# A change to a kernel

A Trainium2 kernel in Tile for eight cores. Each change is traced through the code before it is run; then its result is given, and at the end why.

## The inputs

From the reference program:

~~~python
kernel_name = 'mk_seq_postln_d1_jaxref_r8_69b791'
~~~

The reference program's inputs, by name, type and shape, before any split over the cores:

~~~text
L0_attn_x: bfloat16 [1, 1024, 256]
L0_attn_wq: bfloat16 [256, 256]
L0_attn_wk: bfloat16 [256, 64]
L0_attn_wv: bfloat16 [256, 64]
L0_attn_wo: bfloat16 [256, 256]
L0_ffn_router_weight: bfloat16 [16, 256]
L0_ffn_router_bias: bfloat16 [16]
L0_ffn_gate_up_proj: bfloat16 [16, 256, 512]
L0_ffn_gate_up_proj_bias: bfloat16 [16, 512]
L0_ffn_down_proj: bfloat16 [16, 256, 256]
L0_ffn_down_proj_bias: bfloat16 [16, 256]
~~~

## The kernel

This version passes the check below.

~~~python
import numpy as np
import ml_dtypes
from concourse import bass, mybir
from concourse.libnrt import PhysicalAddress, get_dma_mask_from_physical, logical_to_physical_core_id
F32 = mybir.dt.float32
BF16 = mybir.dt.bfloat16
ALU = mybir.AluOpType
ACTF = mybir.ActivationFunctionType
AX = mybir.AxisListType
ENG = mybir.EngineType
NEG = -30000.0
EPS = 1e-5
def input_shard_spec():
    return {}
def _tables():
    bf = ml_dtypes.bfloat16
    inv = 1.0 / 10000.0 ** (np.arange(0, 8, 2) / 8.0)
    pos = np.arange(192)[None, :] * inv[np.arange(8) % 4][:, None]
    cos, sin = np.cos(pos), np.sin(pos)
    ssin = sin.copy()
    ssin[:4] *= -1.0
    s = 1.0 / np.sqrt(8.0)
    tq = np.concatenate([cos, sin, cos, -ssin], 0)[:, 64:] * s
    tk = np.concatenate([cos, sin, ssin, cos], 0)
    tab = np.tile(np.concatenate([tq, tk], 1), (4, 1)).astype(np.float32)
    ident = np.eye(128).astype(bf)
    m = np.arange(32)
    band = lambda q, k: np.where((k >= q) & (k <= q + 64), 0.0, NEG)
    kk = np.concatenate([np.arange(32), np.arange(64, 96)])
    parts = np.zeros((8, 32, 640))
    parts[:, :, 0:128] = np.tile(np.eye(32), (1, 4))
    parts[:, :, 128:192] = band(m[:, None], kk[None, :])
    for hf in range(2):
        parts[:, :, 192 + 128 * hf : 320 + 128 * hf] = band(m[:, None] + 32 * hf, np.arange(128)[None, :])
    parts[0, 0, 448:480] = NEG
    parts[0, 1, 480:512] = NEG
    parts[:, 0, 576:640] = 1.0
    parts[:, 1, 576:608] = 1.0
    masks = np.tile(parts, (1, 4, 1)).reshape(8 * 128, 640)
    sel = np.zeros((8, 32, 4, 128))
    for r in range(4):
        sel[:, r, r] = 1.0
    sel[0, 4, :, 0:64] = NEG
    sel = np.tile(sel.reshape(8, 32, 512), (1, 4, 1)).reshape(8 * 128, 512)
    dcol = np.zeros((32, 16))
    dcol[0:16] = np.eye(16)
    dcol[16] = 1.0
    dcol = np.tile(dcol, (4, 1))
    return tab, np.concatenate([ident, dcol], 1).astype(bf), masks.astype(bf), sel.astype(bf)
def kernel(tc, ins, outs):
    nc = tc.nc
    x, wq, wk, wv, wo = (ins["L0_attn_" + n] for n in ("x", "wq", "wk", "wv", "wo"))
    rw, rb, gup, gub, dnp, dnb = (
        ins["L0_ffn_" + n]
        for n in ("router_weight", "router_bias", "gate_up_proj", "gate_up_proj_bias", "down_proj", "down_proj_bias")
    )
    out = outs[0]
    tab_d, ident_d, masks_d, sel_d = (
        nc.inline_tensor(a, name=n) for a, n in zip(_tables(), ("ropetab", "identtab", "masktab", "seltab"))
    )
    xf = x[0]
    pid_sp = nc.sync.partition_id()
    with (
        tc.sbuf_pool(name="one", bufs=1) as one,
        tc.sbuf_pool(name="rot", bufs=3) as rot,
        tc.psum_pool(name="ps", bufs=1) as ps,
    ):
        def bank(tag, shape, dtype, name):
            return ps.tile(shape, dtype, name=name, tag=tag)
        recv = one.tile([128, 8, 256], BF16, name="recv")
        mine = one.tile([128, 256], BF16, name="mine")
        cc_cm = tc.collective(replica_groups=[list(range(8))], shared_outs=[recv[:]], sems=1)
        cc = cc_cm.__enter__()
        ms = tc.manual_schedule(engines={ENG.PE, ENG.Activation, ENG.DVE, ENG.SP, ENG.Pool})
        ms.__enter__()
        def T(shape, dtype, name):
            return one.tile(shape, dtype, name=name)
        x_own = T([128, 256], BF16, "x_own")
        x_halo = T([64, 256], BF16, "x_halo")
        wq_s = T([128, 2, 256], BF16, "wq_s")
        wk_s = T([128, 2, 64], BF16, "wk_s")
        wv_s = T([128, 2, 64], BF16, "wv_s")
        idn = T([128, 144], BF16, "idn")
        ident, dcol = idn[:, 0:128], idn[:, 128:144]
        tabq = T([128, 128], F32, "tabq")
        tabk = T([128, 192], F32, "tabk")
        msk = T([128, 640], BF16, "msk")
        sel = T([128, 4, 128], BF16, "sel")
        wo_s = T([128, 2, 256], BF16, "wo_s")
        rw_s = T([16, 256], BF16, "rw_s")
        gub_s = T([128, 512], BF16, "gub_s")
        dnb_s = T([16, 256], BF16, "dnb_s")
        rb_s = T([1, 16], BF16, "rb_s")
        nc.scalar.dma_start(out=wq_s[:], in_=wq.rearrange("(k p) n -> p k n", p=128))
        nc.scalar.dma_start(out=idn[:], in_=ident_d[:, :])
        nc.scalar.dma_start(out=wk_s[:], in_=wk.rearrange("(k p) n -> p k n", p=128))
        nc.scalar.preload_act_table_set("natural_log_exp_and_others")
        nc.sync.dma_start(out=x_own[:], in_=xf[bass.ds(pid_sp * 128, 128), :])
        nc.sync.dma_start(out=x_halo[:], in_=xf[bass.ds((pid_sp * 128 + 960) % 1024, 64), :])
        nc.gpsimd.dma_start(out=tabq[:], in_=tab_d[:, 0:128])
        nc.gpsimd.dma_start(out=tabk[:], in_=tab_d[:, 128:320])
        nc.gpsimd.dma_start(out=wv_s[:], in_=wv.rearrange("(k p) n -> p k n", p=128))
        nc.sync.dma_start(out=msk[:], in_=masks_d[bass.ds(pid_sp * 128, 128), :])
        nc.sync.dma_start(out=sel[:], in_=sel_d[bass.ds(pid_sp * 128, 128), :].rearrange("p (r k) -> p r k", r=4))
        nc.gpsimd.dma_start(out=wo_s[:], in_=wo.rearrange("(k p) n -> p k n", p=128))
        nc.gpsimd.dma_start(out=rw_s[:], in_=rw[:, :])
        nc.gpsimd.dma_start(out=dnb_s[:], in_=dnb[:, :])
        nc.gpsimd.dma_start(out=rb_s[:], in_=rb[:].unsqueeze(0))
        scr = T([128, 512], BF16, "scr")
        nc.vector.memset(scr[:], 0.0)
        GRP = {(i, j): (i, 0, 4) for i in range(2) for j in range(4)}
        NM = {g: T([128, g[2] - g[1], 32], BF16, "NM%d%d" % g[:2]) for g in sorted(set(GRP.values()))}
        for t in NM.values():
            nc.vector.memset(t[:], 0.0)
            nc.vector.memset(t[0:64, :, 4:5], 1.0)
        eps_t = T([128, 1], F32, "eps_t")
        nc.vector.memset(eps_t[:], EPS)
        one_r = T([1, 128], BF16, "one_r")
        nc.vector.memset(one_r[:], 1.0)
        nc.vector.memset(gub_s[:], 0.0)
        nc.vector.memset(gub_s[:].rearrange("p (n two) -> p n two", two=2)[:, :, 1:2], 1.0)
        Va = T([128, 2, 8, 32], BF16, "Va")
        nc.gpsimd.memset(Va[:], 1.0)
        gu_t, dn_t = [], []
        for e in range(0, 16, 2):
            g = T([128, 2, 2, 512], BF16, f"gu{e}")
            d = T([128, 2, 2, 256], BF16, f"dn{e}")
            gu_t.append(g)
            dn_t.append(d)
            nc.sync.dma_start(out=g[:], in_=gup[e : e + 2].rearrange("e (p k) n -> p e k n", p=128))
            if e == 2:
                for b in range(4):
                    nc.sync.dma_start(out=gub_s[32 * b : 32 * b + 16, :], in_=gub[:, :])
            nc.sync.dma_start(out=d[:], in_=dnp[e : e + 2].rearrange("e (c p) n -> p e c n", p=128))
        def warm(dst, n, start=True):
            for _ in range(n):
                nc.tensor.matmul(
                    dst, scr[:, 0:128], scr[:, 0 : dst.shape[-1]], start=start, stop=True, skip_group_check=True
                )
        wm = bank("H", [128, 512], F32, "wm")
        warm(wm[:], 6)
        Wq4 = T([128, 2, 2, 4, 4, 4, 8], BF16, "Wq4")
        wq_v = wq_s[:].rearrange("p k (i j r d) -> p (k i) r j d", i=2, j=4, d=8)
        Wq4v = Wq4[:].rearrange("p k i r j s d -> p (k i) r j s d")
        Wk4 = T([128, 2, 8, 4, 8], BF16, "Wk4")
        wk_v = wk_s[:].rearrange("p k (g d) -> p (k g) d", d=8)
        Wk4v = Wk4[:].rearrange("p k g s d -> p (k g) s d")
        for s in range(4):
            nc.vector.tensor_copy(Wq4v[:, :, :, :, s, :], wq_v)
        nc.vector.tensor_copy(Wk4v[:, :, 0:2, :], wk_v.unsqueeze(2).to_broadcast([128, 16, 2, 8]))
        nc.vector.tensor_copy(Wk4v[:, :, 2:4, 0:4], wk_v[:, :, 4:8].unsqueeze(2).to_broadcast([128, 16, 2, 4]))
        nc.vector.tensor_copy(Wk4v[:, :, 2:4, 4:8], wk_v[:, :, 0:4].unsqueeze(2).to_broadcast([128, 16, 2, 4]))
        xo_p = bank("G", [128, 2, 128], BF16, "xo_p")
        for kc in range(2):
            nc.tensor.transpose(xo_p[:, kc, :], x_own[:, kc * 128 : kc * 128 + 128], ident)
        xT = T([128, 2, 192], BF16, "xT")
        xTo = T([128, 2, 128], BF16, "xTo")
        xTh = T([128, 2, 64], BF16, "xTh")
        nc.vector.tensor_copy(xTo[:], xo_p[:])
        nc.scalar.copy(xT[:, :, 64:192], xTo[:])
        xh_p = bank("F", [128, 2, 64], BF16, "xh_p")
        for kc in range(2):
            nc.tensor.transpose(xh_p[:, kc, :], x_halo[:, kc * 128 : kc * 128 + 128], ident[0:64, 0:64])
        nc.vector.tensor_copy(xTh[:], xh_p[:])
        nc.scalar.copy(xT[:, :, 0:64], xTh[:])
        identT, mq, hk = msk[:, 0:128], msk[:, 128:192], msk[:, 576:640]
        mt = msk[:, 192:448].rearrange("p (h k) -> p h k", h=2)
        hq = msk[:, 448:576]
        pj = [slice(32 * j, 32 * j + 32) for j in range(4)]
        sq, sqt, st = {}, {}, {}
        def sq_masks(i, js, tags):
            for j, tg in zip(js, tags):
                sqt[i, j] = bank(tg, [128, 512], F32, "sq")
                sq[i, j] = sqt[i, j][:, 0:384].rearrange("p (r k) -> p r k", r=4)
            for j in js:
                nc.tensor.matmul(
                    sq[i, j].rearrange("p r (t k) -> p r t k", k=32)[:, :, 0::2, :], identT[pj[j], :],
                    mq[pj[j], :].rearrange("p (t k) -> p t k", t=2).unsqueeze(1).to_broadcast([32, 4, 2, 32]),
                    start=True, stop=False, skip_group_check=True,
                )
            for j in js:
                p2 = slice(32 * j, 32 * j + 2)
                nc.tensor.matmul(
                    sq[i, j][:, :, 0:64], hq[p2, :], hk[p2, :].unsqueeze(1).to_broadcast([2, 4, 64]),
                    start=False, stop=False, skip_group_check=True,
                )
        def sq_scores(i, js):
            for r in range(4):
                for j in js:
                    for b in range(4):
                        nc.tensor.matmul(
                            sq[i, j][32 * b : 32 * b + 32, r, :], Qs[i][pj[j], r, 32 * b : 32 * b + 32],
                            Ks[i][pj[j], 32 * b : 32 * b + 96],
                            start=False, stop=(r == 3), skip_group_check=True, tile_position=(32 * j, 32 * b),
                        )
        def reduce(i, j):
            nc.vector.tensor_reduce(
                out=NM[GRP[i, j]][:, j - GRP[i, j][1], 0:4], in_=sq[i, j], axis=AX.X, op=ALU.max, negate=True
            )
        def st_masks(i, js, tags):
            for j, tg in zip(js, tags):
                st[i, j] = bank(tg, [128, 2, 4, 64], F32, "st")
            for hf in range(2):
                for j in js:
                    nc.tensor.matmul(
                        st[i, j][:].rearrange("p b r q -> p (b r) q")[:, :, 32 * hf : 32 * hf + 32], mt[pj[j], hf, :],
                        identT[pj[j], 0:32].unsqueeze(1).to_broadcast([32, 8, 32]),
                        start=(hf == 0), stop=False, skip_group_check=True,
                    )
        def st_scores(i, js):
            for b in range(2):
                for j in js:
                    nc.tensor.matmul(
                        st[i, j][:, b], Ks[i][pj[j], 64 * b : 64 * b + 128], Qs[i][pj[j], :, 64 * b : 64 * b + 64],
                        start=False, stop=False, skip_group_check=True,
                    )
        def st_shift(i, js):
            for r in range(4):
                for j in js:
                    nc.tensor.matmul(
                        st[i, j][:, :, r, :], sel[pj[j - GRP[i, j][1]], r, :],
                        NTs[GRP[i, j]][pj[j - GRP[i, j][1]], :].rearrange("p (b q) -> p b q", b=2),
                        start=False, stop=(r == 3), skip_group_check=True,
                    )
        def exp(i, j):
            Ps[i, j] = T([128, 2, 4, 64], BF16, f"Ps{i}{j}")
            nc.scalar.activation(Ps[i, j][:], st[i, j][:], ACTF.Exp)
        def av(i, j):
            for r in range(4):
                for b in range(2):
                    nc.tensor.matmul(
                        o_p[i][64 * b : 64 * b + 64, 4 * j + r, :], Ps[i, j][:, b, r, :],
                        Va[:, b, 4 * i + j, :], start=True, stop=True, skip_group_check=True,
                    )
        Ps, o_p, NTs = {}, {}, {}
        Ks = [T([128, 192], BF16, f"Ks{i}") for i in range(2)]
        Qs = [T([128, 4, 128], BF16, f"Qs{i}") for i in range(2)]
        def proj_k(i, dst):
            for kc in range(2):
                w = Wk4[:, kc, 4 * i : 4 * i + 4].rearrange("p g s d -> p (g s d)")
                for c0, c1, t in ((0, 64, xTh), (64, 192, xTo)):
                    nc.tensor.matmul(
                        dst[:, c0:c1], w, t[:, kc, :], start=(kc == 0 and c0 == 0), stop=(kc == 1),
                        skip_group_check=True,
                    )
        def proj_q(i, rs, dst):
            for n, r in enumerate(rs):
                for kc in range(2):
                    w = Wq4[:, kc, i, r].rearrange("p j s d -> p (j s d)")
                    nc.tensor.matmul(
                        dst[:, n, :], w, xTo[:, kc, :], start=(kc == 0), stop=(kc == 1), skip_group_check=True
                    )
        def tq(n):
            return tabq[:].unsqueeze(1).to_broadcast([128, n, 128])
        q0a = bank("E", [128, 2, 128], F32, "q0a")
        q0b = bank("G", [128, 2, 128], F32, "q0b")
        k0 = bank("F", [128, 192], F32, "k0")
        proj_q(0, (0, 1), q0a)
        proj_k(0, k0[:])
        proj_q(0, (2, 3), q0b)
        nc.vector.tensor_tensor(out=Qs[0][:, 0:2], in0=q0a[:], in1=tq(2), op=ALU.mult)
        nc.vector.tensor_tensor(out=Ks[0][:], in0=k0[:], in1=tabk[:], op=ALU.mult)
        nc.vector.tensor_tensor(out=Qs[0][:, 2:4], in0=q0b[:], in1=tq(2), op=ALU.mult)
        sq_masks(0, [0, 1, 2, 3], "ABCD")
        q1 = bank("E", [128, 4, 128], F32, "q1")
        proj_q(1, range(4), q1)
        nc.vector.tensor_tensor(out=Qs[1][:], in0=q1[:], in1=tq(4), op=ALU.mult)
        sq_scores(0, [0, 1, 2, 3])
        kv = bank("H", [128, 320], F32, "kv")
        proj_k(1, kv[:, 0:192])
        for b in range(2):
            for kc in range(2):
                nc.tensor.matmul(
                    kv[:, 192 + 64 * b : 256 + 64 * b], xT[:, kc, 64 * b : 64 * b + 128], wv_s[:, kc, :],
                    start=(kc == 0), stop=(kc == 1), skip_group_check=True,
                )
        def shift_t(g, tag):
            n = 32 * (g[2] - g[1])
            nt = bank(tag, [n, 128], BF16, "nt")
            nc.tensor.transpose(nt[:], NM[g][:].rearrange("p j c -> p (j c)"), ident)
            NTs[g] = T([n, 128], BF16, "NTs%d%d" % g[:2])
            return lambda: nc.vector.tensor_copy(NTs[g][:], nt[:])
        def sq_warm(i, j, n):
            warm(sqt[i, j][:, 384:512], n, False)
        nc.scalar.copy(Va[:, :, :, 0:8], kv[:, 192:320].rearrange("p (b g d) -> p b g d", b=2, d=8))
        reduce(0, 0)
        nc.vector.tensor_tensor(out=Ks[1][:], in0=kv[:, 0:192], in1=tabk[:], op=ALU.mult)
        reduce(0, 1)
        reduce(0, 2)
        reduce(0, 3)
        wm1 = bank("E", [128, 512], F32, "wm1")
        warm(wm1[:], 4)
        sq_masks(1, [0, 1, 2, 3], "EFGH")
        sq_scores(1, [0, 1, 2, 3])
        st_masks(0, [0, 1, 2], "ABC")
        st_scores(0, [0, 1, 2])
        nt_copy = shift_t((0, 0, 4), "D")
        reduce(1, 0)
        nt_copy()
        sq_warm(1, 3, 4)
        st_shift(0, [0, 1, 2])
        reduce(1, 1)
        reduce(1, 2)
        reduce(1, 3)
        st_masks(0, [3], "D")
        st_scores(0, [3])
        st_shift(0, [3])
        for j in range(4):
            exp(0, j)
        st_masks(1, [0, 1, 2], "EFG")
        nt_copy = shift_t((1, 0, 4), "A")
        nt_copy()
        st_scores(1, [0, 1, 2])
        st_masks(1, [3], "H")
        st_scores(1, [3])
        st_shift(1, [0, 1, 2, 3])
        o_p[0] = bank("B", [128, 16, 32], F32, "o0")
        for j in range(4):
            av(0, j)
        for j in range(4):
            exp(1, j)
        at_t = bank("D", [128, 512], F32, "at_p")
        at_p = at_t[:, 0:256]
        nc.tensor.matmul(at_p, ident, x_own[:], start=True, stop=False, skip_group_check=True)
        o_p[1] = bank("A", [128, 16, 32], F32, "o1")
        def at_warm(n):
            warm(at_t[:, 256:512], n, False)
        OT = [T([128, 128], BF16, f"OT{i}") for i in range(2)]
        def norm(i):
            rden = rot.tile([128, 16], F32, name="rden")
            nc.vector.reciprocal(rden[:], o_p[i][:, :, 8])
            On = T([128, 16, 8], BF16, f"On{i}")
            nc.vector.tensor_tensor(
                out=On[:], in0=o_p[i][:, :, 0:8], in1=rden[:].unsqueeze(2).to_broadcast([128, 16, 8]), op=ALU.mult
            )
            return On
        def proj_t(i, On, tag):
            ot_p = bank(tag, [128, 128], BF16, "ot_p")
            nc.tensor.transpose(ot_p[:], On[:].rearrange("p h d -> p (h d)"), ident)
            nc.vector.tensor_copy(OT[i][:], ot_p[:])
        def proj_o(i):
            nc.tensor.matmul(at_p, OT[i][:], wo_s[:, i, :], start=False, stop=(i == 1), skip_group_check=True)
        at_warm(1)
        On0 = norm(0)
        av(1, 0)
        av(1, 1)
        rwT = T([128, 2, 16], BF16, "rwT")
        rwv = rw_s[:].rearrange("e (p k) -> e k p", k=2)
        rwt_p = bank("C", [128, 2, 16], BF16, "rwt_p")
        for kc in range(2):
            nc.tensor.transpose(rwt_p[:, kc, :], rwv[:, kc], ident[0:16, 0:16])
        proj_t(0, On0, "E")
        av(1, 2)
        at_warm(1)
        av(1, 3)
        nc.scalar.copy(rwT[:], rwt_p[:])
        proj_o(0)
        at_warm(4)
        On1 = norm(1)
        proj_t(1, On1, "F")
        at_warm(2)
        proj_o(1)
        G, SETS, PE_BIAS = {}, ("EF", "GH", "AB"), (0, 1)
        gubv = gub_s[:].rearrange("p (c n two) -> p two c n", c=2, two=2)
        def gu_banks(p):
            G[p] = [bank(t, [128, 2, 2, 128], F32, f"gu_p{p}") for t in SETS[p % 3]]
        def bias():
            for p in PE_BIAS:
                gu_banks(p)
            for c in range(2):
                for p in PE_BIAS:
                    for k in range(2):
                        row = slice(64 * p + 32 * k, 64 * p + 32 * k + 17)
                        nc.tensor.matmul(
                            G[p][k][:, c], gubv[row, k, c],
                            dcol[row, 2 * p : 2 * p + 2].unsqueeze(2).to_broadcast([17, 2, 128]),
                            start=(c == 0), stop=False, skip_group_check=True,
                        )
        def gu_half(p, ty, logits=False):
            gw = gu_t[p][:].rearrange("p e k (c n two) -> p e k two c n", c=2, two=2)
            for ee in range(2):
                for kc in range(2):
                    if logits and ee == 0:
                        nc.tensor.matmul(lg, x2T[kc], rwT[:, kc, :], start=False, stop=(kc == 1), skip_group_check=True)
                    for c in range(2):
                        nc.tensor.matmul(
                            G[p][ty][:, c, ee], gw[:, ee, kc, ty, c], x2T[kc],
                            start=(p not in PE_BIAS and ee == 0 and kc == 0 and c == 0),
                            stop=(c == 1 and kc == 1), skip_group_check=True,
                        )
        def gate_up(p, logits=False):
            if p not in PE_BIAS:
                gu_banks(p)
            gu_half(p, 1, logits)
            gu_half(p, 0)
        def layernorm(dst, src):
            st6 = rot.tile([128, 6], F32, name="st6")
            nc.vector.bn_stats(st6[:], src)
            mv = rot.tile([128, 2], F32, name="mv")
            nc.vector.bn_aggr(mv[:], st6[:])
            rstd = rot.tile([128, 1], F32, name="rstd")
            nc.scalar.activation(rstd[:], mv[:, 1:2], ACTF.Ln, bias=eps_t[:])
            nc.scalar.activation(rstd[:], rstd[:], ACTF.Exp, scale=-0.5)
            cen = rot.tile([128, 256], F32, name="cen")
            nc.vector.tensor_scalar(out=cen[:], in0=src, scalar1=mv[:, 0:1], scalar2=None, op0=ALU.subtract)
            nc.vector.tensor_scalar(out=dst, in0=cen[:], scalar1=rstd[:], scalar2=None, op0=ALU.mult)
        x2 = T([128, 256], BF16, "x2")
        x2v = x2[:].rearrange("t (p k) -> t k p", k=2)
        bias()
        wm2 = bank("B", [128, 512], F32, "wm2")
        warm(wm2[:], 5)
        layernorm(x2[:], at_p)
        nc.scalar.preload_act_table_set("silu_and_others")
        lg_t = bank("C", [128, 80], F32, "lg")
        lg, gb_p = lg_t[:, 0:16], lg_t[:, 16:80].rearrange("p (a c e) -> p a c e", a=2, c=2)
        nc.tensor.matmul(lg, one_r[:], rb_s[:], start=True, stop=False, skip_group_check=True)
        for ty in range(2):
            for c in range(2):
                nc.tensor.matmul(
                    gb_p[:, ty, c], gubv[0:16, ty, c], ident[0:16, 0:16], start=False, stop=True, skip_group_check=True
                )
        x2T = []
        for kc in range(2):
            x2t_p = bank("AB"[kc], [128, 128], BF16, "x2t_p")
            nc.tensor.transpose(x2t_p[:], x2v[:, kc], ident)
            t = T([128, 128], BF16, f"x2T{kc}")
            nc.vector.tensor_copy(t[:], x2t_p[:])
            x2T.append(t[:])
        y_t = bank("D", [128, 512], F32, "y_p")
        y_p, sct_p = y_t[:, 0:256], y_t[0:16, 256:384]
        nc.tensor.matmul(y_p, ident, x2[:], start=True, stop=False, skip_group_check=True)
        gate_up(0, logits=True)
        gbT = T([128, 2, 16], F32, "gbT")
        ubT = T([128, 2, 16], F32, "ubT")
        nc.scalar.activation(gbT[:], gb_p[:, 0], ACTF.Copy, scale=1.702)
        nc.scalar.activation(ubT[:], gb_p[:, 1], ACTF.Copy, bias=1.0)
        gate_up(1)
        SILU_MAX = 1.702 * 7.0 / (1.0 + np.exp(-1.702 * 7.0))
        gs, uu, gc, uc, us, aa = {}, {}, {}, {}, {}, {}
        ACT_UP = {5: (1,), 6: (1,), 7: (0, 1)}
        def rt(name):
            return rot.tile([128, 2, 256], BF16, name=name)
        def psum_of(p, ty):
            return G[p][ty][:].rearrange("p c e t -> p c (e t)")
        def act_biased(p, ty, dst, cs):
            for ee in range(2):
                for c in cs:
                    e = 2 * p + ee
                    nc.scalar.activation(
                        dst[:, c, 128 * ee : 128 * ee + 128], G[p][ty][:, c, ee], ACTF.Identity if ty else ACTF.Silu,
                        bias=(ubT if ty else gbT)[:, c, e : e + 1], scale=1.0 if ty else 1.702,
                    )
        def act_u(p):
            uu[p] = rt("uu")
            if p in PE_BIAS:
                nc.scalar.copy(uu[p][:], psum_of(p, 1))
            else:
                act_biased(p, 1, uu[p], ACT_UP.get(p, ()))
        def act_g(p):
            gs[p] = rt("gs")
            if p in PE_BIAS:
                nc.scalar.activation(gs[p][:], psum_of(p, 0), ACTF.Silu, scale=1.702)
            else:
                act_biased(p, 0, gs[p], (0, 1))
        def dve_u(p):
            c0, c1 = 0, 2 - len(ACT_UP.get(p, ()))
            if c1:
                nc.vector.tensor_tensor(
                    out=uu[p][:, c0:c1].rearrange("p c (e t) -> p c e t", e=2), in0=G[p][1][:, c0:c1],
                    in1=ubT[:, c0:c1, 2 * p : 2 * p + 2].unsqueeze(3).to_broadcast([128, c1, 2, 128]), op=ALU.add,
                )
        def clip_u(p):
            uc[p] = rt("uc")
            nc.vector.tensor_scalar(out=uc[p][:], in0=uu[p][:], scalar1=-6.0, scalar2=8.0, op0=ALU.max, op1=ALU.min)
        def clip_g(p, t=slice(0, 256)):
            if t.start == 0:
                gc[p] = rt("gc")
            nc.vector.tensor_scalar(
                out=gc[p][:, :, t], in0=gs[p][:, :, t], scalar1=SILU_MAX, scalar2=1.0 / 1.702, op0=ALU.min, op1=ALU.mult
            )
        def score(p, eng):
            t, o = ((sB[0], 0), (sB[1], 0), (sB[2], 0), (sB[2], 2))[p] if p < 4 else (sBd, 2 * p - 8)
            us[p] = rt("us")
            eng.tensor_tensor(
                out=us[p][:], in0=uc[p][:],
                in1=t[:, o : o + 2, :].rearrange("p e t -> p (e t)").unsqueeze(1).to_broadcast([128, 2, 256]),
                op=ALU.mult,
            )
        def prod(p, t=slice(0, 256)):
            if t.start == 0:
                aa[p] = T([128, 2, 256], BF16, f"aa{p}")
            nc.vector.tensor_tensor(out=aa[p][:, :, t], in0=gc[p][:, :, t], in1=us[p][:, :, t], op=ALU.mult)
        def down(p):
            for ee in range(2):
                for c in range(2):
                    nc.tensor.matmul(
                        y_p, aa[p][:, c, 128 * ee : 128 * ee + 128], dn_t[p][:, ee, c, :], start=False,
                        stop=(p == 7 and ee == 1 and c == 1), skip_group_check=True,
                    )
        lgs = T([128, 16], F32, "lgs")
        nc.vector.tensor_copy(lgs[:], lg)
        top = T([128, 8], F32, "top")
        nc.vector.max(top[:], lgs[:])
        htop = T([128, 1], F32, "htop")
        nc.vector.tensor_scalar(out=htop[:], in0=top[:, 0:1], scalar1=-0.5, scalar2=None, op0=ALU.mult)
        th = T([128, 16], F32, "th")
        act_u(0)
        nc.scalar.activation(th[:], lgs[:], ACTF.Tanh, bias=htop[:], scale=0.5)
        keep = T([128, 16], F32, "keep")
        nc.vector.tensor_scalar(out=keep[:], in0=lgs[:], scalar1=top[:, 3:4], scalar2=None, op0=ALU.is_ge)
        den = T([128, 16], F32, "den")
        nc.vector.tensor_scalar(out=den[:], in0=th[:], scalar1=-1.0, scalar2=1.0, op0=ALU.mult, op1=ALU.add)
        num = T([128, 16], F32, "num")
        nc.vector.scalar_tensor_tensor(
            out=num[:], in0=th[:], scalar=1.0, in1=keep[:], op0=ALU.add, op1=ALU.mult
        )
        nc.vector.reciprocal(den[:], den[:])
        exm = T([128, 16], F32, "exm")
        ssum = T([128, 1], F32, "ssum")
        nc.vector.scalar_tensor_tensor(
            out=exm[:], in0=num[:], scalar=1.0, in1=den[:], op0=ALU.mult, op1=ALU.mult, accum_out=ssum[:]
        )
        nc.vector.reciprocal(ssum[:], ssum[:])
        sc = T([128, 16], BF16, "sc")
        nc.vector.tensor_scalar(out=sc[:], in0=exm[:], scalar1=ssum[:], scalar2=None, op0=ALU.mult)
        sB = [T([128, n, 128], BF16, f"sB{k}") for k, n in enumerate((2, 2, 4))]
        sBd = T([128, 8, 128], BF16, "sBd")
        sc_d = nc.dram_tensor("sc_d", [8, 128], BF16)
        def score_mm(dst, e0, n, start):
            for e in range(n):
                nc.tensor.matmul(
                    dst[:, 128 * e : 128 * e + 128], sc[:, e0 + e : e0 + e + 1].to_broadcast([128, 128]), ident,
                    start=start, stop=True, skip_group_check=True,
                )
        def score_cp(k, src):
            nc.scalar.copy(sB[k][:].rearrange("p e t -> p (e t)"), src)
        act_g(0)
        act_u(1)
        act_g(1)
        gu_banks(2)
        gu_half(2, 1)
        sb0 = y_t[:, 256:512]
        score_mm(sb0, 0, 2, False)
        sb1 = bank("C", [128, 512], F32, "sb1")
        score_mm(sb1, 2, 2, True)
        sct_p = sb1[0:16, 256:384]
        nc.tensor.matmul(sct_p, sc[:], ident, start=True, stop=True, skip_group_check=True)
        score_cp(0, sb0)
        score_cp(1, sb1[:, 0:256])
        scT = T([16, 128], BF16, "scT")
        nc.scalar.copy(scT[:], sct_p)
        clip_u(0)
        clip_g(0)
        clip_u(1)
        clip_g(1)
        gu_half(2, 0)
        nc.sync.dma_start(out=sc_d[:, :], in_=scT[8:16, :])
        nc.sync.dma_start(out=sBd[:], in_=sc_d[:, :].unsqueeze(0).to_broadcast([128, 8, 128]))
        score(1, nc.gpsimd)
        act_u(2)
        dve_u(2)
        gu_banks(3)
        gu_half(3, 1)
        sb2 = bank("C", [128, 512], F32, "sb2")
        score_mm(sb2, 4, 4, True)
        act_g(2)
        score_cp(2, sb2[:])
        gu_half(3, 0)
        score(0, nc.vector)
        prod(0)
        clip_u(2)
        score(2, nc.gpsimd)
        prod(1)
        clip_g(2)
        act_g(3)
        act_u(3)
        down(0)
        dve_u(3)
        clip_u(3)
        score(3, nc.gpsimd)
        clip_g(3)
        prod(2)
        gate_up(4)
        act_u(4)
        act_g(4)
        down(1)
        for p in (4, 5, 6):
            dve_u(p)
            clip_u(p)
            score(p, nc.gpsimd)
            prod(p - 1)
            gate_up(p + 1)
            act_u(p + 1)
            clip_g(p)
            act_g(p + 1)
        clip_u(7)
        score(7, nc.vector)
        prod(6)
        for t in (slice(0, 128), slice(128, 256)):
            clip_g(7, t)
            prod(7, t)
        nc.tensor.matmul(y_p, scT[:], dnb_s[:], start=False, stop=False, skip_group_check=True)
        for p in range(2, 8):
            down(p)
        nc.scalar.preload_act_table_set("natural_log_exp_and_others")
        layernorm(mine[:], y_p)
        nc.scalar.dma_start(out=out[0, 0:128, :], in_=mine[:])
        ms.__exit__(None, None, None)
        for arm in tc.SwitchCoreId([ENG.Pool, ENG.SP]):
            rank = arm.logical % 8
            if rank == 0:
                cc.wait_entry_barrier(synchronizes=[recv[:]])
                n = 0
                for r in range(1, 8):
                    src = logical_to_physical_core_id(arm.logical + r, arm.node_id_4)
                    n += bin(get_dma_mask_from_physical(src, int(arm) % 128)).count("1")
                cc.wait_inc(cc.sems[0], n, acquire=[recv[:]])
                nc.sync.dma_start(
                    out=out[0, 128:1024, :].rearrange("(r p) n -> p r n", p=128), in_=recv[:, 1:8, :]
                )
            else:
                dst = logical_to_physical_core_id(arm.logical - rank, arm.node_id_4)
                pa = PhysicalAddress.from_phys(dst, node_id=arm.node_id_4)
                cc.remote_dma(
                    recv[:, rank, :], mine[:], remote_sem=cc.sems[0], pid=pa.pnc, routing_id=pa.rid,
                    dma_engine_mask=get_dma_mask_from_physical(int(arm) % 128, dst),
                )
        cc_cm.__exit__(None, None, None)
~~~

## The check

Each version is built for the chip and then run in the instruction-level simulator with its race detector on. The run must end, and the outputs must be finite and agree with the reference within bounds. A version can fail by a data race, a semaphore race, a deadlock, NaN or inf, wrong values, a read of memory that it has not written, or a refusal by the build. The simulator fills memory that was never written with NaN and refuses most reads of bytes that still belong to an earlier tile. Tile gives a tile its slot at its first write; tiles of one tag take their slots in the order in which the code first writes them, while other ready work may be reordered; a deadlock over slots is found when the kernel is built.

## Change 1, to the kernel above

~~~diff
--- before.py
+++ after.py
@@ -437,7 +437,7 @@
         gate_up(1)
         SILU_MAX = 1.702 * 7.0 / (1.0 + np.exp(-1.702 * 7.0))
         gs, uu, gc, uc, us, aa = {}, {}, {}, {}, {}, {}
-        ACT_UP = {5: (1,), 6: (1,), 7: (0, 1)}
+        ACT_UP = {4: (1,), 5: (1,), 7: (0, 1)}
         def rt(name):
             return rot.tile([128, 2, 256], BF16, name=name)
         def psum_of(p, ty):
@@ -539,23 +539,23 @@
         act_g(1)
         gu_banks(2)
         gu_half(2, 1)
+        sb1 = bank("C", [128, 512], F32, "sb1")
+        sct_p = sb1[0:16, 256:384]
+        nc.tensor.matmul(sct_p, sc[:], ident, start=True, stop=True, skip_group_check=True)
+        score_mm(sb1, 2, 2, True)
         sb0 = y_t[:, 256:512]
         score_mm(sb0, 0, 2, False)
-        sb1 = bank("C", [128, 512], F32, "sb1")
-        score_mm(sb1, 2, 2, True)
-        sct_p = sb1[0:16, 256:384]
-        nc.tensor.matmul(sct_p, sc[:], ident, start=True, stop=True, skip_group_check=True)
+        scT = T([16, 128], BF16, "scT")
+        nc.scalar.copy(scT[:], sct_p)
+        nc.sync.dma_start(out=sc_d[:, :], in_=scT[8:16, :])
+        nc.sync.dma_start(out=sBd[:], in_=sc_d[:, :].unsqueeze(0).to_broadcast([128, 8, 128]))
         score_cp(0, sb0)
         score_cp(1, sb1[:, 0:256])
-        scT = T([16, 128], BF16, "scT")
-        nc.scalar.copy(scT[:], sct_p)
         clip_u(0)
         clip_g(0)
         clip_u(1)
         clip_g(1)
         gu_half(2, 0)
-        nc.sync.dma_start(out=sc_d[:, :], in_=scT[8:16, :])
-        nc.sync.dma_start(out=sBd[:], in_=sc_d[:, :].unsqueeze(0).to_broadcast([128, 8, 128]))
         score(1, nc.gpsimd)
         act_u(2)
         dve_u(2)
~~~

### Trace

1. Hunks in order.
   - Hunk 1: `ACT_UP` becomes `{4: (1,), 5: (1,), 7: (0, 1)}`. It touches `uu[4]`, `uu[6]` (tag `uu`, 3 slots) and the up banks of pairs 4 and 6.
   - Hunk 2a: `sb1` (tag C), its `sct_p` matmul and `score_mm(sb1, 2, 2, True)` now precede `score_mm(sb0, 0, 2, False)`, and the transpose product precedes the two score products.
   - Hunk 2b: the `scT` copy and the two SP DMAs through `sc_d` into `sBd` move ahead of `score_cp(0)`, `score_cp(1)` and the clips.

2. Does every half of `uu[p]` still get written once before `clip_u(p)`? `act_biased` writes the c in the tuple; `dve_u` writes 0 to `2 - len(...)`.
   - p=4: ACT writes c=1, DVE c=0.
   - p=5: the same split.
   - p=6: the tuple is empty, so ACT writes nothing and DVE writes `0:2`.
   - p=7: ACT writes both, and `dve_u(7)` is not called.
   - p=2 and p=3 keep the full DVE form, so p=6 now has a shape already in use, with `ubT[:, 0:2, 12:14]` broadcast to [128, 2, 2, 128].
   Coverage is complete.

3. Slots of `uu`: first writes run 0, 1, 2, 3, 4, 5, 6, 7.
   - `uu[4]` takes the slot of `uu[1]`, whose last reader `clip_u(1)` is issued long before `act_u(4)`.
   - `uu[6]` is now first written by `dve_u(6)` in trip p=6. `act_u(7)` comes later in that same trip, so the order 6 then 7 holds.
   - `uu[6]` reuses the slot of `uu[3]`, read by `clip_u(3)` earlier on DVE. `uu[7]` reuses that of `uu[4]`, read by `clip_u(4)` in trip 4.
   No wait points forward.

4. Could ACT and DVE collide in a bank? `G[4]` uses `SETS[1]`, so `G[4][1]` is H. ACT reads c=1 and DVE c=0 of that one bank, and the Trainium skill says two engines reading one bank and quadrant at once raise a collision. Tile's bank tracking orders any such pair within a tensor: `act_u(4)` is recorded before `dve_u(4)`, so the DVE read waits. For pair 6 the up bank F now has only a DVE reader, while `act_g(6)` reads E.

5. Bank release after that: `gate_up(7)` reuses G and H, so it needs `act_u(4)`, `act_g(4)` and `dve_u(4)`. All are issued before trip p=6 reaches `gate_up(7)`. `act_u(4)` itself needs only `gate_up(4)`, `ubT` and the slot of `uu[1]` (step 3). No cycle.

6. Does `score_mm(sb1, 2, 2, True)` destroy the transpose already at `sb1[0:16, 256:384]`? Each of its two matmuls has `start=True` and writes columns 0–127 and 128–255. By the Trainium skill's PSUM page, that flag clears the written bits of the whole bank in the touched quadrants but not the data, and columns not written keep theirs. Nothing accumulates onto columns 256–383 afterwards; `sct_p` is one complete start/stop matmul. The copy therefore reads the product intact, on partitions 0–15, all written.

7. Bank C's slot: the first write of `sb1` is now the `sct_p` matmul instead of a score product. The earlier tenant `lg_t` was read by the `lgs`, `gbT` and `ubT` instructions, all issued before. `sb2` still comes later and waits for `score_cp(1)` and the `scT` copy. Tag order rwt_p, lg, sb1, sb2 is unchanged.

8. `sb0` lies in `y_t`, columns 256–511, with `start=False`. The opening `y_p` matmul used `start=True` and cleared bank D's bits. Nothing wrote those columns since, so each score column overwrites. Moving it after the C work changes nothing there.

9. Copy ordering: the `scT` copy is recorded after all three writes of bank C, so it waits for them; meanwhile PE writes D, a different bank. `score_cp(0)` waits for the D matmuls. `sct_p` is rebound to `sb1` before its use, and `scT` is allocated before the copy.

10. DMAs: `scT[8:16]` is written by the copy just above; the store waits on ACT, and the broadcast load reads `sc_d` after the store in the same recorded order as before. SP has no other instruction between old and new positions. `sBd` is first read by `score(4, nc.gpsimd)`, later. `scT` stays live for the `dnb_s` matmul, read only.

11. Weighing: no fault is found. The riskiest access is the late read of `sct_p` after two clearing matmuls in its bank, closed by their disjoint columns 0–255 and by data surviving a bit clear. The forecast is a pass.

Verdict before the run: it passes the check (chance of passing: 94 in 100).

### Result

The version passed the check.

## Why change 1 passed

A near version read memory that it had not written, or went out of bounds:

~~~text
concourse.bass_interp.WorkerFailure: Worker process crashed during simulation: 1 (exit code 1), 2 (exit code 1), 3 (exit code 1), 4 (exit code 1), 5 (exit code 1), 6 (exit code 1), 7 (exit code 1), 8 (exit code 1)
Worker 1 raised RuntimeError: Attempt to read data for psum tensor sb1_757 (id: 45) accessed memory that's potentially conflicting with
- lg_660 (line 69, id: 39)
(The other workers' errors are in this exception's `raised`, and on stderr.)
~~~

From that version to this one:

~~~diff
--- before.py
+++ after.py
@@ -543,11 +543,11 @@
         sct_p = sb1[0:16, 256:384]
         nc.tensor.matmul(sct_p, sc[:], ident, start=True, stop=True, skip_group_check=True)
+        score_mm(sb1, 2, 2, True)
+        sb0 = y_t[:, 256:512]
+        score_mm(sb0, 0, 2, False)
         scT = T([16, 128], BF16, "scT")
         nc.scalar.copy(scT[:], sct_p)
         nc.sync.dma_start(out=sc_d[:, :], in_=scT[8:16, :])
         nc.sync.dma_start(out=sBd[:], in_=sc_d[:, :].unsqueeze(0).to_broadcast([128, 8, 128]))
-        sb0 = y_t[:, 256:512]
-        score_mm(sb0, 0, 2, False)
-        score_mm(sb1, 2, 2, False)
         score_cp(0, sb0)
         score_cp(1, sb1[:, 0:256])
~~~

The riskiest place is bank C's change of tenant from `lg_t` to `sb1`. The moved `sct_p` matmul is now `sb1`'s first write, and its output covers only 16 partitions. By the Trainium skill's PSUM page, its `start=True` clears the written bits only in the quadrant it touches, partitions 0–31. On partitions 32–127 the bits that the `lg` and `gb_p` matmuls set in columns 0–79 stay set.

`score_mm(sb1, 2, 2, True)` keeps this right. Each of its two matmuls writes all 128 partitions with `start=True`, so it overwrites and reads nothing old. Clearing bits leaves data alone, so `sct_p` in columns 256–383 survives for the `scT` copy.

The near version called `score_mm(sb1, 2, 2, False)` after the `sct_p` matmul. In columns 0–79 of partitions 32–127 the first of its two matmuls would add to `lg`'s bytes, and the message says that a read for `sb1` conflicts with `lg`. It names no instruction, but the other reads of `sb1` are of bytes that its own matmuls had written, the `scT` copy's in columns 256–383 and `score_cp(1)`'s in columns 0–255. That leaves the accumulating first score matmul as the reader. By the skill's rule a chip would add old logits and biases to the scores (not run).

`sb0` may keep `False`: the `y_p` matmul with `start=True` on 128 partitions had cleared bank D under the same tile.

The trace in hindsight. Steps 6 and 8 decided it: surviving data in bank C's columns 256–383, and cleared bits in bank D. The gap lies in steps 6 and 7: they note the new first write of `sb1` and the quadrant rule, but not that a 16-partition output clears one quadrant of four. So `True` was tested only as a danger to `sct_p`, never as what makes the reuse of `lg`'s bytes safe. The run shows no failure from the `ACT_UP` split, the `uu` slots or the earlier DMAs.

To carry over. When the first matmul into a reused PSUM bank is moved or swapped, compare the quadrants its `start=True` clears with those that later `start=False` matmuls write; a 16-partition output clears only one.
